# A change to a kernel

A Trainium2 kernel in raw Bass. Each change is traced through the code before it is run; then its result is given, and at the end why.

## The inputs

From the reference program:

~~~python
kernel_name = 'mk_gnn_preln_d4_gnn_r16_561a47'
~~~

The reference program's inputs, by name, type and shape:

~~~text
x: float32 [6250, 128]
src: int32 [200000]
dst: int32 [200000]
edge_attr_17: float32 [200000, 17]
edge_type_16: int32 [200000]
node_type_8: int32 [6250]
L0_gnn_W1: float32 [128, 128]
L0_gnn_att_src1: float32 [4, 32]
L0_gnn_att_dst1: float32 [4, 32]
L0_gnn_b1: float32 [128]
L0_gnn_W2: float32 [128, 128]
L0_gnn_att_src2: float32 [1, 128]
L0_gnn_att_dst2: float32 [1, 128]
L0_gnn_b2: float32 [128]
L1_gnn_W_src: float32 [128, 128]
L1_gnn_b_src: float32 [128]
L1_gnn_W_dst: float32 [128, 128]
L1_gnn_b_dst: float32 [128]
L1_gnn_W_edge: float32 [128, 17]
L1_gnn_b_edge: float32 [128]
L1_gnn_prelu_a: float32 []
L1_gnn_gamma: float32 [128]
L1_gnn_beta: float32 [128]
L2_gnn_k_weight: float32 [8, 128, 128]
L2_gnn_q_weight: float32 [8, 128, 128]
L2_gnn_v_weight: float32 [8, 128, 128]
L2_gnn_a_weight: float32 [8, 128, 128]
L2_gnn_relation_pri: float32 [16, 8]
L2_gnn_relation_att: float32 [16, 8, 16, 16]
L2_gnn_relation_msg: float32 [16, 8, 16, 16]
L2_gnn_skip: float32 [8, 8]
L3_gnn_W: float32 [128, 256]
L3_gnn_b: float32 [128]
~~~

## The kernel

This version passes the check below. Parts that the changes do not touch are left out, as marked.

~~~python
from contextlib import ExitStack
import numpy as np
import concourse.bass as bass
from concourse import mybir
ALU = mybir.AluOpType
ACT = mybir.ActivationFunctionType
AX = mybir.AxisListType
F32 = mybir.dt.float32
I32 = mybir.dt.int32
BF16 = mybir.dt.bfloat16
P = 128
N = 6250
E = 200000
D = 128
NODE_TILES = -(-N // P)
TAIL = N - (NODE_TILES - 1) * P
NT = NODE_TILES + 1
NP = NT * P
G = 4
EB = G * P
NB = -(-E // EB)
U = 2
V = U * G
Q = 4
STEPS = -(-(NB + NODE_TILES - 1) // (2 * U)) * (2 * U)
# ... lines 26 to 32 stand in the diff
TYPES = 8
RELS = 16
ATTRS = 17
BIG = 1.0e30
LN_EPS = 1e-5
PAD_DST = 1 << 20
ROW = 264
def build(nc, src_rows, dst_rows, etype_rows, attr_t, x, node_type, W1, att_src1, att_dst1, b1, W2, att_src2,
          att_dst2, b2, w_src_t, b_src, w_dst_t, b_dst, w_edge_t, b_edge, prelu_a, gamma, beta, k_w, q_w, v_w,
          a_w, pri, rel_att, rel_msg, skip, W3_t, b3, W1_t, W2_t, out):
    ctx = ExitStack()
    with ctx:
        def sb(name, shape, dt=F32):
            return ctx.enter_context(nc.sbuf_tensor(name, shape, dt))
        phase = {"ctx": ExitStack(), "sems": []}
        def sem(name):
            s = phase["ctx"].enter_context(nc.semaphore(name))
            phase["sems"].append(s)
            return s
        X = sb("X", [P, NT, D])
        Y = sb("Y", [P, NT, D])
        LK = sb("LK", [P, NT, D])
        ACC = sb("ACC", [P, NT * 136])
        MX = sb("MX", [P, NT, 8])
        src_c = sb("src_c", [P, NI * V], I32)
        ndst_c = sb("ndst_c", [P, NI * V])
        et_c = sb("et_c", [P, NI * V], BF16)
        first_c = sb("first_c", [P, NI * V], BF16)
        last_c = sb("last_c", [P, NI * V], BF16)
        tile_row = sb("tile_row", [1, STEPS], I32)
        iota = sb("iota", [P, P])
        iota_p = sb("iota_p", [P, 1])
        ident = sb("ident", [P, P])
        ones = sb("ones", [P, P])
        mean = sb("mean", [P, NT])
        rstd = sb("rstd", [P, NT])
        work = sb("work", [P, 19640])
        def carve(specs):
            at, found = 0, {}
            for name, cols in specs:
                found[name] = work[:, at:at + cols]
                at += cols
            assert at <= 19640, at
            return found
        psum = [ctx.enter_context(nc.psum_tensor(f"ps{i}", [P, 1024], F32)) for i in range(4)]
        block_row = nc.dram_tensor("block_row", [1, STEPS], I32, kind="Internal").ap()
        pen_rows = nc.dram_tensor("pen_rows", [STEPS, 2 * EB], F32, kind="Internal").ap()
        tab_132 = nc.dram_tensor("tab_gat1", [NP, 136], F32, kind="Internal").ap()
        tab_129 = nc.dram_tensor("tab_gat2", [NP, 130], F32, kind="Internal").ap()
        tab_sum = nc.dram_tensor("tab_sum", [NP, 128], F32, kind="Internal").ap()
        tab_rel = nc.dram_tensor("tab_rel", [NP * RELS, 264], F32, kind="Internal").ap()
        tab_mean = nc.dram_tensor("tab_mean", [NP, 129], F32, kind="Internal").ap()
        block = ctx.enter_context(nc.Block())
        def wait(e, s, v):
            if isinstance(v, int) and v <= 0:
                return
            e.wait_ge(s, v)
        def swdge_sem(name):
            return ctx.enter_context(nc.semaphore(name))
        s_met = ctx.enter_context(nc.semaphore("s_met"))
        s_cleared = ctx.enter_context(nc.semaphore("s_cleared"))
        met = [0]
        def move(e, to, of):
            return e.tensor_scalar(to, of, 1.0, None, ALU.mult)
        def chain(name):
            s = sem(f"v_{name}")
            n = [0]
            def begin(e):
                def done(ins):
                    n[0] += 1
                    ins.then_inc(s, 1)
                    e.wait_ge(s, n[0])
                return done
            return s, begin
        def rounds(e, body, step=2):
            for par in range(step):
                body(par, 0, par)
            with e.Fori(1, NG // step) as i:
                for par in range(step):
                    body(step * i + par, i, par)
# ... lines 113 to 150 left out
        w = carve([("first", NB), ("last", NB), ("cnt", 8), ("lt", NB), ("krow", STEPS), ("ge0", STEPS),
                   ("ge1", STEPS), ("upper", P), ("kcol", 8), ("bcol", NST), ("tcol", NST), ("bidx", NST),
                   ("thr", 2), ("rows", 3 * EB), ("rowsf", 5 * EB), ("pens", 2 * EB), ("bri", STEPS), ("c128", 1), ("brow", STEPS), ("fl", 2 * NB)])
# ... lines 154 to 171 left out
        def _(e, w=w):
            e.iota(w["krow"], pattern=[[1, STEPS]], base=0, channel_multiplier=0,
                   allow_small_or_imprecise_dtypes=True).then_inc(s_kio, 1)
            e.iota(w["kcol"][:, 0:NST], pattern=[[ST, NST]], base=0, channel_multiplier=1,
                   allow_small_or_imprecise_dtypes=True).then_inc(s_kio, 1)
        assert NB <= 512 and STEPS <= 512
        def turned(a, g):
            k = a * G + g
            return psum[(3, 0, 1)[k // 8]][:, (k % 8) * P:(k % 8) * P + ST]
        @block.vector
        def _(e, w=w):
            n = [0]
            def done(ins):
                n[0] += 1
                ins.then_inc(vS, 1)
                e.wait_ge(vS, n[0])
# ... lines 188 to 196 left out
            T = slice(0, NTT)
# ... lines 198 to 212 left out
            done(e.tensor_copy(tile_row[:, :], psum[0][0:1, 0:STEPS]))
            done(e.tensor_tensor(w["brow"][0:1, :], psum[1][0:1, 0:STEPS], w["krow"][0:1, :], ALU.add))
            done(e.tensor_scalar(w["bri"][0:1, :].bitcast(I32), w["brow"][0:1, :], float(NB - 1), None, ALU.min))
            S = slice(0, ST)
            done(e.tensor_tensor(w["bcol"][S, :], psum[2][S, 0:NST], w["kcol"][S, 0:NST], ALU.add))
            done(e.tensor_scalar(w["bidx"][S, :].bitcast(I32), w["bcol"][S, :], float(NB - 1), None, ALU.min))
            done(e.tensor_copy(w["tcol"][S, :], psum[2][S, 512:512 + NST]))
# ... lines 220 to 227 left out
            for j in range(NST):
# ... lines 229 to 235 left out
                wait(e, s_pen, 16 * j)
                e.tensor_scalar(w["pens"][S, :], w["rowsf"][S, 3 * EB:5 * EB], -BIG, None, ALU.mult).then_inc(vP, 1)
# ... lines 238 to 244 left out
        def _(e, w=w):
# ... lines 246 to 253 left out
            e.matmul(psum[0][0:1, 0:STEPS], ones[0:NTT, 0:1], w["ge1"][0:NTT, :], start=True, stop=True)
            e.matmul(psum[1][0:1, 0:STEPS], w["cnt"][0:NTT, 5:6], w["ge0"][0:NTT, :], start=True, stop=True)
            for j in range(NST):
                e.matmul(psum[2][0:ST, j:j + 1], w["ge0"][0:NTT, j * ST:(j + 1) * ST], w["cnt"][0:NTT, 5:6],
                         start=True, stop=True)
                ins = e.matmul(psum[2][0:ST, 512 + j:513 + j], w["ge1"][0:NTT, j * ST:(j + 1) * ST],
                               w["c128"][0:NTT, :], start=True, stop=True)
            ins.then_inc(pS0, 1)
            for j in range(NST):
                e.wait_ge(vR, 1 + (6 + 5 * G) * j + 6)
                for a in range(5):
                    for g in range(G):
                        ins = e.transpose(turned(a, g),
                                          w["rowsf"][0:ST, a * EB + g * P:a * EB + (g + 1) * P], ident[0:ST, 0:ST])
                ins.then_inc(pR0, 1)
        @block.sync
        def _(e, w=w):
# ... lines 271 to 273 left out
            for j in range(NST):
                e.wait_ge(vP, j + 1)
                e.dma_start(pen_rows[j * ST:(j + 1) * ST, :], w["pens"][0:ST, :]).then_inc(s_pen, 16)
            e.wait_ge(s_pen, 16 * NST)
        @block.gpsimd
        def _(e, w=w):
            e.wait_ge(vS, 24)
            for j in range(NST):
                if j:
                    e.wait_ge(vR, 1 + (6 + 5 * G) * (j - 1) + 4)
                for a, rows in enumerate((src_rows, dst_rows, etype_rows)):
                    e.indirect_dma_start(w["rows"][0:ST, a * EB:(a + 1) * EB].bitcast(I32), None, rows,
                                         bass.IndirectOffsetOnAxis(ap=w["bidx"][0:ST, j:j + 1].bitcast(I32), axis=0)
# ... lines 287 to 294 left out
        def layer_norm(name):
# ... lines 296 to 298 left out
            def _(e):
                n = [0]
                def done(ins):
                    n[0] += 1
                    ins.then_inc(vL, 1)
                    e.wait_ge(vL, n[0])
                mb = mean[:, :].unsqueeze(2).to_broadcast([P, NT, D])
# ... lines 306 to 313 left out
        def node_pass(name, normed, width, weights, tab, tw, evac, evac_count, w):
# ... lines 315 to 322 left out
            def _(e):
                def body(n, i, par):
                    t = bass.ds(n * GT, GT)
                    o = hs[:, par, :].rearrange("p (t d) -> p t d", t=GT)
                    if normed:
                        e.scalar_tensor_tensor(o, Y[:, t, :], 0.0, rstd[:, t].unsqueeze(2).to_broadcast([P, GT, D]),
# ... lines 329 to 332 left out
                    wait(e, s_st[par], 16 * i)
                    k = [0]
                    def done(ins):
                        k[0] += 1
                        ins.then_inc(vE, 1)
                        e.wait_ge(vE, evac_count * n + k[0])
                    evac(e, t, ob[:, par], done)
                    assert k[0] == evac_count
                rounds(e, body)
            @block.tensor
            def _(e):
                def body(n, i, par):
# ... lines 345 to 349 left out
                    wait(e, vE, evac_count * n)
# ... lines 351 to 362 left out
            def _(e):
                def body(n, i, par):
                    e.wait_ge(vE, evac_count * (n + 1))
                    e.dma_start(tab_v[:, bass.ds(n * GT, GT), :], ob[:, par, :, 0:tw]).then_inc(s_st[par], 16)
# ... lines 367 to 372 left out
        def edge_pass(name, kind, H, C, tab, rw, idx, w, acc_w):
            soft = kind in ("gat", "hgt")
            GW = H * (C + 1) if soft else acc_w
            voff = D if kind == "hgt" else 0
            lw = {"gat": H, "hgt": D, "sum": D, "mean": 0}[kind]
            R = U * H
            acc = ACC[:, 0:NT * acc_w].rearrange("p (t c) -> p t c", c=acc_w)
            st = w["st"].bitcast(I32).rearrange("p (a v) -> p a v", a=Q)
            g_ = w["g"].rearrange("p (a v c) -> p a v c", a=Q, v=V)
            O = w["O"].rearrange("p (a v c) -> p a v c", a=Q, v=V)
            split = kind in ("hgt", "sum")
            LAG_L, LAG_X, LAG_S, LAG_M = (0, 0, 1, 2) if kind == "mean" else (1, 2, 3, 4)
            PEEL = 2 if soft else 1
            s_idx, s_go = sem(f"a_{name}_idx"), sem(f"g_{name}_go")
            s_row = [swdge_sem(f"s_{name}_rows{i}") for i in range(Q)]
            vA, pS, vG = sem(f"v_{name}_onehot"), sem(f"p_{name}_scatter"), sem(f"v_{name}_merge")
            vE = sem(f"v_{name}_msg")
            if lw:
# ... lines 391 to 397 left out
                psQ = psum[1][:, 0:V * lw].rearrange("p (v c) -> p v c", v=V)
            psS = psum[2][:, :].rearrange("p (u c) -> p u c", u=U)
            if soft:
                lo = w["lo"].rearrange("p (a c) -> p a c", a=2)
                lastf = w["lastf"].rearrange("p (a v) -> p a v", a=Q)
                Rm = w["R"].rearrange("p (a v c) -> p a v c", a=2, v=V)
                pR, pB, pBb, vB, vC, vD, aX, vF, aW, aO = (sem(f"{x}_{name}") for x in (
# ... lines 405 to 407 left out
                s_pens = [sem(f"s_{name}_pens{i}") for i in range(Q)]
                psR, psB = psum[3][:, 0:EB], psum[3][:, 512:512 + G * R]
                pen = w["pen"].rearrange("p (a q c) -> p a q c", a=2, q=2)
                fw, m = w["fw"], w["m"]
                dif, ex, mk, mn, dd, ab, tmp = (w[x] for x in ("dif", "ex", "mk", "mn", "dd", "ab", "tmp"))
                CB, CC, CD, CF = 2, 2, 3, 2 + 2 * U + 3
                by_head = H == 1
                CG = 1 + U * (1 if by_head else 2)
            elif kind == "sum":
                z = w["z"]
                rp, rn = w["rp"], w["rn"]
                Rm = w["R"].rearrange("p (a v c) -> p a v c", a=2, v=V)
                aT_attr = w["attr"].rearrange("p (a u c) -> p a u c", a=2, u=U)
                s_attr_turn = sem(f"s_{name}_attr_begun")
                s_attr = [sem(f"s_{name}_attr{i}") for i in range(Q)]
                vZ, aZ = sem(f"v_{name}_z"), sem(f"a_{name}_relu")
                CG = U
            else:
                CG = U
            out_w = GW + H + 1 if soft else acc_w
            def chunk(g, u):
                return g * U + u
            def act_idx(e, n, i, slot, par):
                wait(e, s_row[slot], 16 * V * i)
                e.activation(st[:, slot, :], idx[:, bass.ds(n * V, V)], ACT.Copy).then_inc(s_idx, 1)
            AO = V + 3
            def act_distance(e, n, i, slot, par):
                wait(e, vD, CD * (n - Q + 1))
                e.activation(lastf[:, slot, :], last_c[:, bass.ds(n * V, V)], ACT.Copy).then_inc(aO, 1)
                wait(e, pS, n - Q + 1)
                for v in range(V):
                    e.activation(O[:, slot, v, :], iota[:, :], ACT.Abs, bias=ndst_c[:, bass.ds(n * V + v, 1)]
                                 ).then_inc(aO, 1)
            def act_onehot(e, n, i, slot, par):
                e.wait_ge(aO, AO * n + V + 1)
                wait(e, pT, n)
# ... lines 444 to 447 left out
            def act_turn(e, n, i, slot, par):
                e.wait_ge(pT, n + 1)
                wait(e, pL, n - 1)
# ... lines 451 to 454 left out
            def act_scale(e, n, i, slot, par):
                e.wait_ge(vF, CF * n + CF)
                e.activation(ab, dd, ACT.Exp).then_inc(aW, 1)
            def act_relu(e, n, i, slot, par):
                e.wait_ge(vZ, n + 1)
                wait(e, vE, n)
                e.activation(rp, z, ACT.Relu).then_inc(aZ, 1)
                e.activation(rn, z, ACT.Relu, scale=-1.0).then_inc(aZ, 1)
            def pool_rows(e, n, i, slot, par):
                e.wait_ge(s_idx, n + 1)
                if kind == "mean":
                    wait(e, pS, n - Q + 1)
                else:
                    wait(e, vE, n - Q + 1)
                e.sem_inc(s_go, 1)
                for v in range(V):
                    e.indirect_dma_start(g_[:, slot, v, 0:rw], None, tab,
                                         bass.IndirectOffsetOnAxis(ap=st[:, slot, v:v + 1], axis=0)
                                         ).then_inc(s_row[slot], 16)
            def sync_pens(e, n, i, slot, par):
                wait(e, vC, CC * (n - 1))
                e.sem_inc(s_pen_turn, 1)
                for u in range(U):
                    e.dma_start(pen[u * H:(u + 1) * H, par].rearrange("p q c -> p (q c)"),
                                pen_rows[bass.ds(n * U + u, 1), :].to_broadcast([H, 2 * EB])
                                ).then_inc(s_pens[slot], 16)
            def sync_attr(e, n, i, slot, par):
                wait(e, pL, n - 1)
                e.sem_inc(s_attr_turn, 1)
                bs = load_values(e, block_row, n, "block", NB - 1)
                for u in range(U):
                    e.dma_start(aT_attr[0:ATTRS, par, u, :], attr_t[:, bass.ds(bs[u] * EB, EB)]
                                ).then_inc(s_attr[slot], 16)
            def pe_turn(e, n, i, slot, par):
                if soft:
                    e.wait_ge(aO, AO * n + AO - 1)
                else:
                    e.wait_ge(vA, 2 * n + 1)
                wait(e, aT, n)
                for v in range(V):
                    ins = e.transpose(psT[:, v * P:(v + 1) * P], O16[:, v, :], ident16)
                ins.then_inc(pT, 1)
            def pe_attr(e, n, i, slot, par):
                wait(e, vZ, n)
                e.wait_ge(s_attr[slot], 16 * U * (i + 1))
                for g in range(G):
                    for u in range(U):
                        v = chunk(g, u)
                        e.matmul(psQ[:, v, :], aT_attr[0:ATTRS, par, u, g * P:(g + 1) * P],
                                 w["w_edge"][0:ATTRS, :], start=v % 4 == 0, stop=False, skip_group_check=True)
            def pe_lookup(e, n, i, slot, par):
                ts = load_values(e, tile_row, n, "tile", NT - 1)
                e.wait_ge(aT, n + 1)
                if soft:
                    wait(e, vB, CB * n)
                for g in range(G):
                    for u in range(U):
                        v = chunk(g, u)
                        t = bass.ds(ts[u], 1)
                        if split:
                            for k3, src in enumerate(parts3):
                                ins = e.matmul(psQ[:, v, :], OT[:, par, v, :],
                                               src[:, t, :].rearrange("p t c -> p (t c)"),
                                               start=soft and k3 == 0, stop=k3 == 2, skip_group_check=not soft)
                        else:
                            ins = e.matmul(psQ[:, v, :], OT[:, par, v, :],
                                           LK[:, t, 0:lw].rearrange("p t c -> p (t c)"), start=True, stop=True)
                ins.then_inc(pL, 1)
            def pe_rows(e, n, i, slot, par):
                e.wait_ge(vB, CB * n + CB)
                wait(e, vC, CC * n)
                for g in range(G):
                    ins = e.transpose(psR[0:R, g * P:(g + 1) * P], lo[:, par, g * R:(g + 1) * R], ident[:, :])
                ins.then_inc(pR, 1)
            def pe_cols(e, n, i, slot, par):
                e.wait_ge(vC, CC * n + CC)
                wait(e, vD, CD * n)
                e.sem_inc(pBb, 1)
                for g in range(G):
                    ins = e.transpose(psB[:, g * R:(g + 1) * R], m[0:R, g * P:(g + 1) * P], ident[0:R, 0:R])
                ins.then_inc(pB, 1)
            def pe_scatter(e, n, i, slot, par):
                if kind == "mean":
                    e.wait_ge(vA, n + 1)
                    e.wait_ge(s_row[slot], 16 * V * (i + 1))
                else:
                    e.wait_ge(vE, n + 1)
                    if soft:
                        e.wait_ge(aO, AO * (n + 1))
                    else:
                        e.wait_ge(vA, 2 * n + 2)
                if not soft:
                    wait(e, vG, CG * n)
                elif not isinstance(n, int) or n > 0:
                    e.wait_ge(vG, CG * (n - 1) + 1)
                for u in range(U):
                    for g in range(G):
                        v = chunk(g, u)
                        rhs = g_[:, slot, v, 0:out_w] if kind == "mean" else Rm[:, par, v, 0:out_w]
                        ins = e.matmul(psS[:, u, 0:out_w], O[:, slot, v, :], rhs, start=g == 0, stop=g == G - 1)
                ins.then_inc(pS, 1)
            def dve_onehot(e, n, i, slot, par):
                wait(e, pS, n - Q + 1)
                cols = ndst_c[:, bass.ds(n * V, V)].unsqueeze(2).to_broadcast([P, V, P])
                row = iota[:, :].unsqueeze(1).to_broadcast([P, V, P])
                if kind == "sum":
# ... lines 561 to 590 stand in the diff
            def dve_diff(e, n, i, slot, par):
                e.wait_ge(pB, n + 1)
                wait(e, aX, n)
                e.tensor_tensor(dif, lo[:, par, :], psB, ALU.subtract).then_inc(vD, 1)
                wait(e, pS, n - 1)
                f3 = lastf[:, slot, :].unsqueeze(2)
                e.wait_ge(aO, AO * n + 1)
                e.tensor_tensor(Rm[:, par, :, GW:GW + H], psB.rearrange("p (v h) -> p v h", h=H),
                                f3.to_broadcast([P, V, H]), ALU.mult).then_inc(vD, 1)
                e.tensor_copy(Rm[:, par, :, GW + H:GW + H + 1], f3).then_inc(vD, 1)
            def dve_msg(e, n, i, slot, par):
                if soft:
                    e.wait_ge(aX, n + 1)
                    x3 = ex.rearrange("p (v h) -> p v h", v=V).unsqueeze(3).to_broadcast([P, V, H, C + 1])
                    e.tensor_tensor(Rm[:, par, :, 0:GW].rearrange("p v (h c) -> p v h c", h=H),
                                    g_[:, slot, :, voff:voff + GW].rearrange("p v (h c) -> p v h c", h=H),
                                    x3, ALU.mult).then_inc(vE, 1)
                elif kind == "sum":
                    e.wait_ge(aZ, 2 * n + 2)
                    wait(e, pS, n - 1)
                    e.scalar_tensor_tensor(Rm[:, par].rearrange("p v c -> p (v c)"), rn, w["neg_a"], rp,
                                           ALU.mult, ALU.add).then_inc(vE, 1)
            def dve_z(e, n, i, slot, par):
                e.wait_ge(s_row[slot], 16 * V * (i + 1))
# ... lines 615 to 673 stand in the diff
                if key not in regs:
                    regs[key] = [e.alloc_register(f"{name}_{what}{u}") for u in range(U)]
                e.load(regs[key], row[0:1, bass.ds(n * U, U)])
                return [e.snap(r, min_val=0, max_val=most) for r in regs[key]]
            def run(e, tick, lag):
                for n in range(PEEL * Q):
                    tick(n, n // Q, n % Q, False)
                with e.Fori(PEEL, NI // Q) as i:
                    for k in range(Q):
                        tick(Q * i + k, i + 0, k, True)
                for n in range(NI, NI + lag):
                    tick(n, n // Q, n % Q, False)
            def stage(e, fn, lag, n, i, k, steady, *more):
                if not steady and not 0 <= n - lag < NI:
                    return None
                slot = (k - lag) % Q
                return fn(e, n - lag, i + (k - lag) // Q, slot, slot % 2, *more)
            @block.sync
            def _(e):
                if soft:
                    run(e, lambda *a: stage(e, sync_pens, LAG_L, *a), LAG_L)
                elif kind == "sum":
                    run(e, lambda *a: stage(e, sync_attr, 0, *a), 0)
            @block.gpsimd
            def _(e):
                run(e, lambda *a: stage(e, pool_rows, 0, *a), 0)
            @block.scalar
            def _(e):
                def tick(*a):
                    stage(e, act_idx, 0, *a)
                    if soft:
                        stage(e, act_turn, LAG_L, *a)
                        stage(e, act_scale, LAG_M, *a)
                        stage(e, act_distance, 0, *a)
                        stage(e, act_exp, LAG_X, *a)
                        stage(e, act_onehot, 0, *a)
                    elif kind == "sum":
                        stage(e, act_turn, LAG_L, *a)
                        stage(e, act_relu, LAG_X, *a)
                run(e, tick, LAG_M if soft else LAG_X)
            @block.tensor
# ... lines 715 to 722 stand in the diff
                    elif kind == "sum":
                        stage(e, pe_turn, LAG_L, *a)
                        stage(e, pe_scatter, LAG_S, *a)
                        stage(e, pe_attr, LAG_L, *a)
                        stage(e, pe_lookup, LAG_L, *a)
                    else:
                        stage(e, pe_scatter, LAG_S, *a)
                run(e, tick, LAG_S)
            @block.vector
# ... lines 732 to 751 stand in the diff
            specs = [("st", Q * V), ("g", Q * V * rw), ("O", Q * V * P)] + list(extra)
            if soft:
                specs += [("OT", V * P if H == HH else 2 * V * P),
                          ("R", 2 * V * (GW + H + 1)), ("lo", 2 * V * H), ("lastf", Q * V), ("pen", 4 * EB),
                          ("fw", EB), ("m", EB), ("dif", V * H), ("ex", V * H), ("mk", U * H), ("mn", U * H),
                          ("dd", 2 * U * H), ("ab", 2 * U * H), ("tmp", U * GW), ("O16", V * P // 2),
                          ("ident16", P // 2)]
            found = carve([a for a in specs if a[0] not in in_lk])
            at = NT * D // 2
            for name, cols in specs:
                if name in in_lk:
                    found[name] = LK[:, :, :].rearrange("p t d -> p (t d)")[:, at:at + cols]
                    at += cols
            assert at <= NT * D
            return found
        def hi_of(t):
            return halves_of(t)[:, 0:NT * D].rearrange("p (t d) -> p t d", t=NT)
        def lo_of(t):
            return halves_of(t)[:, NT * D:2 * NT * D].rearrange("p (t d) -> p t d", t=NT)
        def halves_of(t):
            return t[:, :, :].rearrange("p t d -> p (t d)").bitcast(BF16)
        def split_lookup(name, tmp):
            s, begin = chain(f"split_{name}")
            @block.vector
            def _(e):
                done = begin(e)
                done(e.tensor_copy(hi_of(Y), LK[:, :, :]))
                done(e.tensor_tensor(LK[:, :, :], LK[:, :, :], hi_of(Y), ALU.subtract))
                done(e.tensor_copy(lo_of(Y), LK[:, :, :]))
                done(e.tensor_tensor(tmp, LK[:, :, :], lo_of(Y), ALU.subtract))
                done(e.tensor_copy(hi_of(LK), tmp))
        HH, HC = 8, 16
        def gat_weights(name, Wm, Wt, a_s, a_d, H, w):
            C = D // H
            s_w, v_w_, p_w = sem(f"s_{name}_w"), sem(f"v_{name}_w"), sem(f"p_{name}_w")
            blk = w["blk"]
            @block.vector
            def _(e):
                e.memset(blk[:, 0:2 * H], 0.0).then_inc(v_w_, 1)
                e.memset(w["ob"], 1.0).then_inc(v_w_, 1)
                e.wait_ge(v_w_, 2)
                e.wait_ge(p_w, 1)
                e.tensor_copy(w["W"][:, D:D + 2 * H], psum[0][:, 0:2 * H]).then_inc(v_w_, 1)
                e.wait_ge(v_w_, 3)
            @block.sync
            def _(e):
                e.dma_start(w["W"][:, 0:D], Wm).then_inc(s_w, 16)
                e.dma_start(w["Wt"], Wt).then_inc(s_w, 16)
                e.wait_ge(v_w_, 1)
                for k, att in enumerate((a_s, a_d)):
                    for h in range(H):
                        e.dma_start(blk[h * C:(h + 1) * C, k * H + h:k * H + h + 1],
                                    att[h:h + 1, :].rearrange("a c -> c a"),
                                    allow_slow_non_contiguous=True).then_inc(s_w, 16)
                e.wait_ge(s_w, 16 * (2 + 2 * H))
            @block.tensor
            def _(e):
                e.wait_ge(s_w, 16 * (2 + 2 * H))
                e.matmul(psum[0][:, 0:2 * H], w["Wt"], blk[:, 0:2 * H], start=True, stop=True).then_inc(p_w, 1)
                e.wait_ge(v_w_, 3)
        def gat_layer(name, normed, Wm, Wt, a_s, a_d, H, tab):
            C = D // H
            GW = H * (C + 1)
            TW = GW + H
            w = carve([("hs", 2 * GT * D), ("hT", 2 * GT * D), ("ob", 2 * GT * TW), ("W", D + 2 * H), ("Wt", D),
                       ("blk", 2 * H), ("sl", GT * H)])
            gat_weights(name, Wm, Wt, a_s, a_d, H, w)
            acc = ACC[:, 0:NT * GW].rearrange("p (t c) -> p t c", c=GW)
            def evac(e, t, ob, done):
                for a, b in PAIRS:
                    for j in range(a, b):
                        done(e.tensor_copy(ob[:, j, 0:GW].rearrange("p (h c) -> p h c", h=H)[:, :, 0:C],
                                           proj(j, j + 1, 0, D)[:, 0, :].rearrange("p (h c) -> p h c", h=H)
                                           if j % 2 == 0 else
                                           proj(j - 1, j + 1, 0, D)[:, 1, :].rearrange("p (h c) -> p h c", h=H)))
                    done(e.tensor_copy(ob[:, a:b, GW:TW], proj(a, b, D, D + H)))
                    done(e.tensor_copy(w["sl"].rearrange("p (t h) -> p t h", t=GT)[:, a:b],
                                       proj(a, b, D + H, D + 2 * H)))
                sl = w["sl"].rearrange("p (t h) -> p t h", t=GT)
                done(move(e, LK[:, t, 0:H], sl))
                done(e.tensor_tensor(sl, sl, ob[:, :, GW:TW], ALU.add))
                done(e.scalar_tensor_tensor(MX[:, t, 0:H], sl, 0.2, sl, ALU.mult, ALU.max))
                done(move(e, acc[:, t, :], ob[:, :, 0:GW]))
            node_pass(name, normed, D + 2 * H, w["W"], tab, TW, evac, GT + 2 * 3 + 4, w)
            meeting()
            we = edge_work(H, TW, C, True)
# ... lines 838 to 842 left out
            edge_pass(name, "gat", H, C, tab, TW, src_c, we, GW)
# ... lines 844 to 856 left out
        def _(e, w=w):
            done = c_neg(e)
            H, C = 4, 32
            a4 = ACC[:, 0:NT * H * (C + 1)].rearrange("p (t h c) -> p t h c", h=H, c=C + 1)
            rd = w["rden"][:, 0:NT * H].rearrange("p (t h) -> p t h", h=H)
            done(e.tensor_scalar(rd.unsqueeze(3), a4[:, :, :, C:C + 1], 1e-16, None, ALU.add))
            done(e.reciprocal(rd, rd))
            done(e.tensor_tensor(Y[:, :, :].rearrange("p t (h c) -> p t h c", h=H), a4[:, :, :, 0:C],
                                 rd.unsqueeze(3).to_broadcast([P, NT, H, C]), ALU.mult))
            e.wait_ge(s_b1, 16)
            done(e.tensor_tensor(Y[:, :, :], Y[:, :, :], w["b1"].unsqueeze(1).to_broadcast([P, NT, D]), ALU.add))
# ... lines 868 to 886 left out
        def _(e, w=w):
            done = c_l2n(e)
            a3 = ACC[:, 0:NT * (D + 1)].rearrange("p (t c) -> p t c", c=D + 1)
            rd = w2_["rden"].unsqueeze(2)
            big = [P, NT, D]
            done(e.tensor_scalar(rd, a3[:, :, D:D + 1], 1e-16, None, ALU.add))
            done(e.reciprocal(rd, rd))
            done(e.tensor_tensor(Y[:, :, :], a3[:, :, 0:D], rd.to_broadcast(big), ALU.mult))
            e.wait_ge(s_b2, 16)
            done(e.tensor_tensor(Y[:, :, :], Y[:, :, :], w2_["b2"].unsqueeze(1).to_broadcast(big), ALU.add))
# ... lines 897 to 901 left out
            done(e.tensor_tensor(Y[:, :, :], Y[:, :, :], rd.to_broadcast(big), ALU.mult))
# ... lines 903 to 925 left out
        def evac_pair(w):
            def evac(e, t, ob, done):
                for a, b in PAIRS:
                    done(e.tensor_copy(ob[:, a:b, 0:D], proj(a, b, 0, D)))
                    done(e.tensor_tensor(w["ev"].rearrange("p (t c) -> p t c", t=GT)[:, a:b], proj(a, b, D, 2 * D),
                                         w["bias"][:, 0:D].unsqueeze(1).to_broadcast([P, b - a, D]), ALU.add))
# ... lines 932 to 936 left out
        w = edge_work(1, D, D, False, [("OT", V * P), ("z", V * D), ("rp", V * D), ("rn", V * D), ("R", 2 * V * D),
# ... lines 938 to 958 left out
        edge_pass("l1", "sum", 1, D, tab_sum, D, src_c, w, D)
# ... lines 960 to 971 left out
        def _(e, w=w):
            done = c_bn(e)
            a3 = ACC[:, 0:NT * D].rearrange("p (t c) -> p t c", c=D)
            big = [P, NT, D]
            done(e.tensor_reduce(w["part"], a3[:, 0:NODE_TILES, :].rearrange("p t c -> p c t"), AX.X, ALU.add))
            e.wait_ge(p_bn, 1)
            done(e.tensor_scalar(w["mean"], psum[0][:, 0:D], 1.0 / N, None, ALU.mult))
            done(e.tensor_tensor(Y[:, :, :], a3, w["mean"].unsqueeze(1).to_broadcast(big), ALU.subtract))
# ... lines 980 to 987 left out
            done(e.tensor_tensor(Y[:, :, :], Y[:, :, :], w["rs"].unsqueeze(1).to_broadcast(big), ALU.mult))
            done(e.tensor_tensor(Y[:, :, :], Y[:, :, :], w["beta"].unsqueeze(1).to_broadcast(big), ALU.add))
# ... lines 990 to 1030 left out
        def _(e, w=w):
# ... lines 1032 to 1036 left out
            done(e.tensor_tensor(bd[:, 0].rearrange("p r (h c) -> p (r h) c", h=HH),
                                 bd[:, 0].rearrange("p r (h c) -> p (r h) c", h=HH),
                                 w["prib"].unsqueeze(2).to_broadcast([P, RELS * HH, HC]), ALU.mult))
# ... lines 1040 to 1048 left out
        def wait_ob(e, n, j):
            per = (GT + 1 - j % 2) // 2
            wait(e, s_ob[j % 2], (n * per + j // 2) * 16)
        @block.vector
        def _(e, w=w):
            def body(n, i, par):
                t = bass.ds(n * GT, GT)
                wait(e, pN, n)
                e.scalar_tensor_tensor(w["hs"].rearrange("p (t d) -> p t d", t=GT), Y[:, t, :], 0.0,
                                       rstd[:, t].unsqueeze(2).to_broadcast([P, GT, D]),
# ... lines 1059 to 1061 left out
                for ty in range(TYPES):
                    wait(e, pP, n * TYPES + max(ty - 1, 0))
                    e.scalar_tensor_tensor(hm[:, ty % 2, :], ntb[:, bass.ds(n * (GT * D), GT * D)], float(ty),
# ... lines 1065 to 1080 left out
        def _(e, w=w):
# ... lines 1082 to 1084 left out
            def body(n, i, par):
                e.wait_ge(vN, n + 1)
                wait(e, vRl, JR * n)
                wait(e, aRl, JR * n)
# ... lines 1089 to 1091 left out
                wait(e, aK, 2 * n)
                wait(e, vK, n)
# ... lines 1094 to 1104 left out
                for j in range(GT):
                    for rb in range(RB):
                        k = j * RB + rb
                        for q in range(2):
                            if q == 0:
                                wait(e, aRl, JR * n + k)
                            else:
                                wait(e, vRl, JR * n + k)
# ... lines 1113 to 1134 left out
        def _(e, w=w):
            def body(n, i, par):
                for j in range(GT):
                    e.wait_ge(vRl, JR * n + (j + 1) * RB)
                    e.wait_ge(aRl, JR * n + (j + 1) * RB)
                    e.dma_start(tabr[bass.ds(n * GT + j, 1)].rearrange("t p c -> p (t c)"),
# ... lines 1141 to 1149 left out
        def _(e, w=w):
            done = c_hz(e)
            done(e.memset(ACC[:, :], 0.0))
            done(e.memset(MX[:, :, :], -BIG))
# ... lines 1154 to 1183 left out
        def _(e, w=w):
# ... lines 1185 to 1187 left out
            done(e.tensor_scalar(rd.unsqueeze(3), a4[:, :, :, HC:HC + 1], 1e-30, None, ALU.max))
            done(e.reciprocal(rd, rd))
            done(e.tensor_tensor(Y[:, :, :].rearrange("p t (h c) -> p t h c", h=HH), a4[:, :, :, 0:HC],
                                 rd.unsqueeze(3).to_broadcast([P, NT, HH, HC]), ALU.mult))
# ... lines 1192 to 1200 left out
            for ty in range(TYPES):
                done(e.tensor_scalar(w["oht"], w["ntc"], float(ty), None, ALU.is_equal))
                done(e.tensor_tensor(gt, w["oht"].unsqueeze(2).to_broadcast([P, NT, HH]),
                                     sk[:, ty:ty + 1, :].to_broadcast([P, NT, HH]), ALU.mult))
# ... lines 1205 to 1207 left out
            def body(n, i, par):
                t = bass.ds(n * GT, GT)
                move(e, w["hs"].rearrange("p (t d) -> p t d", t=GT), Y[:, t, :]).then_inc(vn2, 1)
                e.wait_ge(an2, n + 1)
                for ty in range(TYPES):
                    wait(e, pp2, n * TYPES + max(ty - 1, 0))
                    e.scalar_tensor_tensor(hm[:, ty % 2, :], ntb[:, bass.ds(n * (GT * D), GT * D)], float(ty),
                                           w["hT"], ALU.is_equal, ALU.mult).then_inc(vm2, 1)
                e.wait_ge(pp2, n * TYPES + TYPES)
                for h in range(HH):
                    e.wait_ge(vn2, n + 1)
                    ins = e.tensor_tensor(Y[:, t, h * HC:(h + 1) * HC],
                                          psum[1][:, 0:GT * D].rearrange("p (t c) -> p t c", t=GT)[
                                              :, :, h * HC:(h + 1) * HC],
                                          gate[:, t, h:h + 1].to_broadcast([P, GT, HC]), ALU.mult)
# ... lines 1223 to 1227 left out
        def _(e, w=w):
            hm = w["hm"].rearrange("p (a c) -> p a c", a=2)
            def body(n, i, par):
# ... lines 1231 to 1234 left out
                wait(e, vx2, n)
# ... lines 1236 to 1285 left out
        def _(e, w=w):
            done = c_fin(e)
            a3 = ACC[:, 0:NT * (D + 1)].rearrange("p (t c) -> p t c", c=D + 1)
            cnt = w["cnt"].unsqueeze(2)
            done(e.tensor_scalar(cnt, a3[:, :, D:D + 1], 1.0, None, ALU.max))
            done(e.reciprocal(w["cnt"], w["cnt"]))
            done(e.tensor_tensor(Y[:, :, :], a3[:, :, 0:D], cnt.to_broadcast([P, NT, D]), ALU.mult))
# ... lines 1293 to 1302 left out
def kernel(**inputs):
# ... lines 1304 to 1330 left out
    for name, v in arrays.items():
        args[name] = nc.dram_tensor(f"in_{name}", v.shape, mybir.dt.from_np(v.dtype), kind="ExternalInput").ap()
    out = nc.dram_tensor("out_x", (N, D), F32, kind="ExternalOutput").ap()
# ... lines 1334 to 1336 left out
~~~

## The check

Each version is built for the chip and then run in the instruction-level simulator with its race detector on. The run must end, and the outputs must be finite and agree with the reference within bounds. A version can fail by a data race, a semaphore race, a deadlock, NaN or inf, wrong values, a read of memory that it has not written, or a refusal by the build. The simulator fills memory that was never written with NaN and refuses most reads of bytes that still belong to an earlier tile.

## Change 1, to the kernel above

~~~diff
--- before.py
+++ after.py
@@ -26,7 +26,7 @@
 NI = STEPS // U
 ST = 110
 NST = STEPS // ST
-assert NI % Q == 0 and NST * ST == STEPS and ST % U == 0 and ST <= P
+assert U == 2 and NI % Q == 0 and NST * ST == STEPS and ST % U == 0 and ST <= P
 IPT = ST // U
 GT = 5
 NG = NT // GT
@@ -561,30 +561,34 @@
                     wait(e, pT, n)
                     e.scalar_tensor_tensor(O16, row, -1.0, cols, ALU.mult, ALU.is_equal).then_inc(vA, 1)
                 e.scalar_tensor_tensor(O[:, slot], row, -1.0, cols, ALU.mult, ALU.is_equal).then_inc(vA, 1)
-            def dve_logits(e, n, i, slot, par):
+            def dve_terms(e, n, i, slot, par):
                 e.wait_ge(s_row[slot], 16 * V * (i + 1))
                 e.wait_ge(pL, n + 1)
                 if kind == "gat":
                     l3 = lo[:, par, :].rearrange("p (v h) -> p v h", h=H)
                     e.tensor_tensor(l3, g_[:, slot, :, GW:GW + H], psQ, ALU.add).then_inc(vB, 1)
-                    e.wait_ge(vB, CB * n + 1)
+                else:
+                    wait(e, pS, n - 1)
+                    pr = w["R"][:, par * V * out_w:par * V * out_w + V * D].rearrange("p (v c) -> p v c", v=V)
+                    e.tensor_tensor(pr, g_[:, slot, :, 0:D], psQ, ALU.mult).then_inc(vB, 1)
+            def dve_logits(e, n, i, slot, par):
+                e.wait_ge(vB, CB * n + 1)
+                if kind == "gat":
                     e.scalar_tensor_tensor(lo[:, par, :], lo[:, par, :], 0.2, lo[:, par, :],
                                            ALU.mult, ALU.max).then_inc(vB, 1)
                 else:
-                    wait(e, pS, n - 1)
                     flat = w["R"][:, par * V * out_w:par * V * out_w + V * D]
-                    pr = flat.rearrange("p (v c) -> p v c", v=V)
-                    e.tensor_tensor(pr, g_[:, slot, :, 0:D], psQ, ALU.mult).then_inc(vB, 1)
-                    e.wait_ge(vB, CB * n + 1)
                     e.tensor_reduce(lo[:, par, :], flat.rearrange("p (q c) -> p q c", c=C), AX.X,
                                     ALU.add).then_inc(vB, 1)
-            def dve_scans(e, n, i, slot, par):
+            def dve_scan(e, n, i, slot, par):
                 r = slice(0, R)
                 e.wait_ge(pR, n + 1)
                 e.wait_ge(s_pens[slot], 16 * U * (i + 1))
                 wait(e, pB, n)
                 e.tensor_tensor_scan(fw[r, :], pen[r, par, 0, :], psR[r, :], -BIG, ALU.add,
                                      ALU.max).then_inc(vC, 1)
+            def dve_scan_back(e, n, i, slot, par):
+                r = slice(0, R)
                 e.wait_ge(vC, CC * n + 1)
                 e.tensor_tensor_scan(m[r, ::-1], pen[r, par, 1, ::-1], fw[r, ::-1], -BIG,
                                      ALU.add, ALU.max).then_inc(vC, 1)
@@ -615,59 +619,68 @@
                 e.wait_ge(pL, n + 1)
                 wait(e, aZ, 2 * n)
                 e.tensor_tensor(z.rearrange("p (v c) -> p v c", v=V), g_[:, slot], psQ, ALU.add).then_inc(vZ, 1)
-            def dve_newmax(e, n, i, slot, par):
-                c = [0]
+            def dve_step_max(e, n, i, slot, par):
+                e.wait_ge(pS, n + 1)
+                e.tensor_scalar(mk.rearrange("p (u h) -> p u h", u=U),
+                                psS[:, :, GW + H:GW + H + 1].to_broadcast([P, U, H]), -1.0, BIG,
+                                ALU.add, ALU.mult).then_inc(vF, 1)
+            def dve_new_max(e, n, i, slot, par):
+                c = [1]
                 def done(ins):
                     c[0] += 1
                     ins.then_inc(vF, 1)
                     e.wait_ge(vF, CF * n + c[0])
                 ts = load_values(e, tile_row, n, "tile", NT - 1)
-                e.wait_ge(pS, n + 1)
+                e.wait_ge(vF, CF * n + 1)
+                mk3 = mk.rearrange("p (u h) -> p u h", u=U)
+                dd4 = dd.rearrange("p (q u h) -> p q u h", q=2, u=U)
+                done(e.tensor_tensor(mk3, mk3, psS[:, :, GW:GW + H], ALU.add))
                 wait(e, aW, n)
-                mk3 = mk.rearrange("p (u h) -> p u h", u=U)
-                mn3 = mn.rearrange("p (u h) -> p u h", u=U)
-                dd4 = dd.rearrange("p (q u h) -> p q u h", q=2, u=U)
-                done(e.tensor_scalar(mk3, psS[:, :, GW + H:GW + H + 1].to_broadcast([P, U, H]), -1.0, BIG, ALU.add, ALU.mult))
-                done(e.tensor_tensor(mk3, mk3, psS[:, :, GW:GW + H], ALU.add))
                 for u in range(U):
                     mx = MX[:, bass.ds(ts[u], 1), 0:H].rearrange("p t h -> p (t h)")
                     done(move(e, dd4[:, 0, u, :], mx))
                     done(e.tensor_tensor(mx, mx, mk3[:, u, :], ALU.max))
-                done(e.tensor_tensor(mn3, dd4[:, 0], mk3, ALU.max))
+                e.tensor_tensor(mn.rearrange("p (u h) -> p u h", u=U), dd4[:, 0], mk3, ALU.max).then_inc(vF, 1)
+                return ts
+            def dve_drops(e, n, i, slot, par):
+                mk3 = mk.rearrange("p (u h) -> p u h", u=U)
+                mn3 = mn.rearrange("p (u h) -> p u h", u=U)
+                dd4 = dd.rearrange("p (q u h) -> p q u h", q=2, u=U)
+                e.wait_ge(vF, CF * n + CF - 2)
                 e.tensor_tensor(dd4[:, 0], dd4[:, 0], mn3, ALU.subtract).then_inc(vF, 1)
                 e.tensor_tensor(dd4[:, 1], mk3, mn3, ALU.subtract).then_inc(vF, 1)
-                return ts
             def dve_scaled(e, n, i, slot, par):
                 e.wait_ge(aW, n + 1)
                 ab4 = ab.rearrange("p (q u h) -> p q u h", q=2, u=U)
                 e.tensor_tensor(tmp.rearrange("p (u h c) -> p u h c", u=U, h=H),
                                 psS[:, :, 0:GW].rearrange("p u (h c) -> p u h c", h=H),
                                 ab4[:, 1].unsqueeze(3).to_broadcast([P, U, H, C + 1]), ALU.mult).then_inc(vG, 1)
-            def dve_merge(e, n, i, slot, par, ts):
-                c = [1 if soft else 0]
-                def done(ins):
-                    c[0] += 1
-                    ins.then_inc(vG, 1)
-                    e.wait_ge(vG, CG * n + c[0])
+            def dve_merge(e, n, i, slot, par, u, ts):
                 if soft:
-                    e.wait_ge(vG, CG * n + 1)
                     ab4 = ab.rearrange("p (q u h) -> p q u h", q=2, u=U)
                     t4 = tmp.rearrange("p (u h c) -> p u h c", u=U, h=H)
-                    for u in range(U):
+                    per = 1 if by_head else 2
+                    e.wait_ge(vG, CG * n + 1 + per * u)
+                    if by_head:
                         a2 = acc[:, bass.ds(ts[u], 1), :].rearrange("p t c -> p (t c)")
-                        if by_head:
-                            done(e.scalar_tensor_tensor(a2, a2, ab4[:, 0, u, 0:1], t4[:, u, 0, :],
-                                                        ALU.mult, ALU.add))
-                            continue
-                        a3 = acc[:, bass.ds(ts[u], 1), :].rearrange("p t (h c) -> p (t h) c", h=H)
-                        done(e.tensor_tensor(a3, a3, ab4[:, 0, u].unsqueeze(2).to_broadcast([P, H, C + 1]), ALU.mult))
-                        done(e.tensor_tensor(a3, a3, t4[:, u], ALU.add))
-                else:
-                    ts = load_values(e, tile_row, n, "tile", NT - 1)
-                    e.wait_ge(pS, n + 1)
-                    for u in range(U):
-                        a2 = acc[:, bass.ds(ts[u], 1), :].rearrange("p t c -> p (t c)")
-                        done(e.tensor_tensor(a2, a2, psS[:, u, 0:acc_w], ALU.add))
+                        e.scalar_tensor_tensor(a2, a2, ab4[:, 0, u, 0:1], t4[:, u, 0, :],
+                                               ALU.mult, ALU.add).then_inc(vG, 1)
+                        return
+                    a3 = acc[:, bass.ds(ts[u], 1), :].rearrange("p t (h c) -> p (t h) c", h=H)
+                    e.tensor_tensor(a3, a3, ab4[:, 0, u].unsqueeze(2).to_broadcast([P, H, C + 1]), ALU.mult
+                                    ).then_inc(vG, 1)
+                    e.wait_ge(vG, CG * n + 2 + per * u)
+                    e.tensor_tensor(a3, a3, t4[:, u], ALU.add).then_inc(vG, 1)
+                    return
+                if u:
+                    e.wait_ge(vG, CG * n + u)
+                a2 = acc[:, bass.ds(ts[u], 1), :].rearrange("p t c -> p (t c)")
+                e.tensor_tensor(a2, a2, psS[:, u, 0:acc_w], ALU.add).then_inc(vG, 1)
+            def dve_sums(e, n, i, slot, par):
+                ts = load_values(e, tile_row, n, "tile", NT - 1)
+                e.wait_ge(pS, n + 1)
+                for u in range(U):
+                    dve_merge(e, n, i, slot, par, u, ts)
             regs = {}
             def load_values(e, row, n, what, most):
                 key = (id(e), what)
@@ -715,8 +728,8 @@
             def _(e):
                 def tick(*a):
                     if soft:
+                        stage(e, pe_turn, LAG_L, *a)
                         stage(e, pe_rows, LAG_X, *a)
-                        stage(e, pe_turn, LAG_L, *a)
                         stage(e, pe_lookup, LAG_L, *a)
                         stage(e, pe_cols, LAG_X, *a)
                         stage(e, pe_scatter, LAG_S, *a)
@@ -732,20 +745,26 @@
             def _(e):
                 def tick(*a):
                     if soft:
+                        stage(e, dve_terms, LAG_X, *a)
+                        stage(e, dve_step_max, LAG_M, *a)
                         stage(e, dve_logits, LAG_X, *a)
-                        ts = stage(e, dve_newmax, LAG_M, *a)
-                        stage(e, dve_scans, LAG_X, *a)
+                        ts = stage(e, dve_new_max, LAG_M, *a)
+                        stage(e, dve_scan, LAG_X, *a)
+                        stage(e, dve_drops, LAG_M, *a)
+                        stage(e, dve_scan_back, LAG_X, *a)
                         stage(e, dve_scaled, LAG_M, *a)
+                        stage(e, dve_merge, LAG_M, *a, 0, ts)
                         stage(e, dve_diff, LAG_X, *a)
-                        stage(e, dve_merge, LAG_M, *a, ts)
+                        stage(e, dve_merge, LAG_M, *a, 1, ts)
+                        stage(e, dve_msg, LAG_X, *a)
+                    elif kind == "sum":
+                        stage(e, dve_sums, LAG_M, *a)
+                        stage(e, dve_z, LAG_X, *a)
+                        stage(e, dve_onehot, 0, *a)
                         stage(e, dve_msg, LAG_X, *a)
                     else:
-                        if kind == "sum":
-                            stage(e, dve_z, LAG_X, *a)
                         stage(e, dve_onehot, 0, *a)
-                        stage(e, dve_merge, LAG_M, *a, None)
-                        if kind == "sum":
-                            stage(e, dve_msg, LAG_X, *a)
+                        stage(e, dve_sums, LAG_M, *a)
                 run(e, tick, LAG_M)
         def edge_work(H, rw, C, soft, extra=(), in_lk=()):
             GW = H * (C + 1)
~~~

### Trace

1. Hunks in order.
- The assert gains `U == 2`.
- `dve_logits` splits into `dve_terms` (psQ, g_, lo or R; vB) and `dve_logits` (lo; vB).
- `dve_scans` splits into `dve_scan` and `dve_scan_back` (fw, m, psR; vC).
- `dve_newmax` becomes `dve_step_max`, `dve_new_max` and `dve_drops` (mk, mn, dd, MX, psS; vF).
- `dve_merge` handles one u per call (tmp, ab, acc; vG). `dve_sums` serves sum and mean.
- On the tensor queue `pe_turn` moves ahead of `pe_rows`.
- The vector tick is reordered. For "sum", `dve_sums` now runs first.

2. Assert and arguments. U is 2, so it holds. `stage(e, dve_merge, LAG_M, *a, 0, ts)` calls `fn(e, n-lag, i', slot, slot%2, 0, ts)`, matching `(…, par, u, ts)`. In prologue ticks 0 to 3, `ts` is None, but stage returns before the merge. `dve_sums` loads its own ts. No other vector stage reloads the tile registers between `dve_new_max` and merge 1.

3. vB. Terms raises it to 2n+1 and logits waits `CB * n + 1`, then raises it to 2n+2. `pe_rows` waits 2n+2. For hgt, `wait(e, pS, n - 1)` still precedes the write of the product into R[par]; n=2 waits for scatter 0, the last reader of that half. The name `flat` is rebuilt in logits. Operands are unchanged, so nothing new arises for legality.

4. vC. Scan gives 2n+1, and scan_back waits `CC * n + 1` and gives 2n+2. fw is rewritten by scan(n+1) after `wait(e, pB, n+1)`; `pe_cols(n)` waited vC for 2n+2, so scan_back(n) had finished.

5. vF, with CF = 2+4+3 = 9. Step_max gives 1, and new_max waits 9n+1. With `c = [1]` the add gives 2, the two passes over u give 3 to 6, and mn gives 7. Drops waits 9n+7 and gives 8 and 9. `act_scale` waits 9n+9. All counts agree.

6. Does step_max(n) overwrite mk too early, now that it comes before `wait(e, aW, n)`? The readers are the add, the maxima and the second subtraction of n-1. `dve_scaled(n-1)` waited aW ≥ n, and `act_scale(n-1)` waited vF ≥ 9n, which covers them all. dd and mn are still written after the aW wait. This is ordered.

7. vG for soft kinds. When by_head, CG=3: scaled 1, merge 0 waits 3n+1 and gives 2, merge 1 waits 3n+2 and gives 3. With several heads, CG=5: merge 0 waits 5n+1, gives 2, waits 5n+2, gives 3; merge 1 waits 5n+3, gives 4, waits 5n+4, gives 5. Both blocks may name one tile, and merge 1 waits for merge 0. Merge 0 of n+1 waits CG(n+1)+1, which includes merge 1 of n. The read of acc is therefore safe.

8. What lost its wait? Merge 1's last increment is no longer waited at once. scaled(n+1) rewrites tmp, which merge 1(n) reads; both are on VectorE. Between them new_max(n+1) waits for completions of later vector instructions. The Trainium skill's PSUM page gives a strict FIFO, and its VectorE page has the next op, if it is held, starting after the pipe empties. That caveat concerns stale reads after writes, while this is a write after a read. ab is read by merge 1(n) and rewritten by `act_scale(n+1)`, which waits vF for 9(n+1)+9. Those drops come after merge 1(n) on the FIFO, with several completed and waited instructions between. It holds through the waits on later VectorE increments of vF rather than through vG itself.

9. psS. step_max, the add in new_max and scaled read it. scatter(n+1) waits vG ≥ CG*n+1, the completion of scaled(n). The first two readers are waited on by vF before scaled. No bank conflict follows.

10. Deadlock in soft, tick T. Vector terms(T-2) needs lookup(T-2), from tensor tick T-1, and step_max(T-4) needs scatter(T-4), also tick T-1. new_max needs aW from scalar tick T-1. Tensor turn(T-1) needs aO 11(T-1)+10 and aT T-1, both from scalar tick T-1. rows(T-2) needs logits(T-2), which comes before scan. lookup(T-1) needs aT T: `act_turn(T-1)`, early in scalar tick T, itself needing only turn(T-1). cols(T-2) needs scan_back, reached after scan and drops. scaled(T-4) needs act_scale(T-4), which needs drops, already passed. diff needs cols. msg needs act_exp(T-2), whose visible predecessor act_distance(T) needs diff(T-4) and scatter(T-4). scatter(T-3) needs scaled(T-4) and msg(T-3). There is no backward edge. `act_exp` is left out whole and the body of `act_onehot` in part, so only the waits in the printed part are taken.

11. First trips: at T=2 terms(0) and rows(0) run; pB ≤ 0 is skipped. At T=4 the first step_max(0) runs after scatter(0) of T=3. Steady ticks start at n=8, where n-4=4. The last tick, NI+3, runs only lag 4 stages: scaled and merges of NI-1, fed by drops(NI-1) and act_scale(NI-1). It terminates.

12. Sum. `dve_merge` for u=0 has no vG wait; can it read acc before merge u=1 of n-1 lands, when both touch one tile? `dve_sums(n)` waits pS ≥ n+1, and `pe_scatter(n)` did `wait(e, vG, CG * n)` with CG=2: 2n includes u=1 of n-1. For n=1 that is vG ≥ 2. u=1 waits 2n+1. Ordered, and mean takes the same path.

13. Sum's tick order. sums(T-4) needs scatter(T-4), from tick T-1. z(T-2) needs lookup(T-2), tick T-1. onehot(T) waits pT T, turn(T-1), whose vA 2(T-1)+1 is from tick T-1. scatter(T-3) needs sums(T-4), now earlier. No cycle appears; mean keeps its old order.

14. Phase end. The last merge of NI-1 was waited before and now is not. The next vector phase reads ACC, and vG may be cleared at `meeting()`. The barrier body is in lines left out, so whether it drains VectorE cannot be read. If it only increments from the sequencer, an early read or a clear race would be possible; the printed lines do not show that.

15. Weighing: counts, cycle order and per-step hazards all close. The riskiest new access is acc at u=0 in `dve_sums`, closed by `wait(e, vG, CG * n)` in `pe_scatter`. The residual risk is the unwaited last merge at the meeting. The forecast is a pass, with a race as the main alternative.

Verdict before the run: it passes the check (chance of passing: 71 in 100).

### Result

The version failed with a semaphore race.

~~~text
SemaphoreRace: Pool (I-4031) clears semaphore 135:v_gat1_merge from 1100 to 0 but is not ordered after these increments of it, which may then land after it:
  DVE (I-4007) (incremented it to 1100)
~~~

## Trying a fix

Step 14 found it. `v_gat1_merge` is `vG`; 1100 is CG 5 times NI 220, merge 1's last increment, which DVE no longer awaits before Pool clears `vG`. One wait after `run(e, tick, LAG_M)` serves every kind, including the same slip in `dve_sums`.

~~~diff
--- before.py
+++ after.py
@@ -767,4 +767,5 @@
                         stage(e, dve_sums, LAG_M, *a)
                 run(e, tick, LAG_M)
+                e.wait_ge(vG, CG * NI)
         def edge_work(H, rw, C, soft, extra=(), in_lk=()):
             GW = H * (C + 1)
~~~

Each step raises `vG` exactly CG times: 5 with several heads, 3 by head, 2 for sum and mean. The final wait is therefore reachable and covers the last merge before the meeting, for the clear and for later reads of ACC. It adds no cycle, because every merge precedes it on the vector queue. A later pass could still show a second fault in the reordered hgt or sum stages, but their printed waits close. Chance of passing: 91 in 100.

The patched version passed the check.

The passing run confirms that the last increment of `vG` lacked a wait and that the check finds no second fault behind it. The patch cures the fault and keeps the finer stages and their order; it gives up only the overlap of the last merge with the meeting. The wait also covers the sum and mean passes, but no run tested those alone, and the patched version was not run on a chip.

## Why change 1 failed

A clear of a semaphore must be ordered after every increment that it wipes out; the rule comes from the message. Before the change, the inner `done` of `dve_merge` protected these lines: it followed each increment, the last one included, with `e.wait_ge(vG, CG * n + c[0])`.

On a chip (not run), the Trainium skill's PSUM page says a sequencer-only increment does not wait for engine work, so an increment landing after the clear likely leaves the semaphore at 1. The next VectorE reader of ACC could also see stale data, since the skill's VectorE page asks for a semaphore on a same-engine read after write.

The trace in hindsight. Step 14 found the exact place and then set the matter aside because the body of `meeting()` is left out. The printed code gave good reason to expect the race, though without `meeting()` it could not prove it: the new vector block ends at `run(e, tick, LAG_M)`, and no other printed queue waits for more than `CG * (n - 1) + 1` of a soft `vG`. The kernel also ends another block on such a wait, as in `e.wait_ge(v_w_, 3)`.

Step 11 checked the last tick only for termination and did not ask who waits for the final count of `vG`. Step 10 says that `act_turn(T-1)` needs only turn(T-1), but its `wait(e, pL, n - 1)` also needs lookup(T-3), which tensor tick T-2 gives, so no cycle follows. The other counts recheck correctly: CF = 9, AO = 11, and 5 or 3 for CG. Step 8's ordering of `tmp`, by VectorE's waits on later increments of `vF`, also stands in the patched version and was not reported there.

To carry over. When a wait after each instruction is turned into a wait before the next one, check the last instruction of the last trip: the clear of its semaphore and any read of its data must still be ordered after its increment. A wait at the end of the block is one way to do this.
